# A change to a kernel

A Trainium2 kernel in raw Bass. Each change is traced through the code before it is run; then its result is given, and at the end why.

## The inputs

From the reference program:

~~~python
kernel_name = 'mk_conv_attn_hybrid_d2_conv_nchw384_r4_ec6125'
~~~

The reference program's inputs, by name, type and shape:

~~~text
x: float32 [16, 96, 16, 16]
L0_conv_weight_coord: float32 [1, 4, 2]
L0_conv_radius: float32 [1, 4, 1, 1]
L0_conv_weights: float32 [1, 96, 4]
L1_attn_w_attn: float32 [96, 288]
L1_attn_w_proj: float32 [96, 96]
L1_ffn_W1: float32 [384, 96]
L1_ffn_b1: float32 [384]
L1_ffn_W2: float32 [96, 384]
L1_ffn_b2: float32 [96]
~~~

## The kernel

This version passes the check below. Parts that the changes do not touch are left out, as marked.

~~~python
from contextlib import ExitStack
import numpy as np
import concourse.bass as bass
from concourse import mybir
F32 = mybir.dt.float32
BF16 = mybir.dt.bfloat16
ALU = mybir.AluOpType
ACT = mybir.ActivationFunctionType
AX = mybir.AxisListType
ds = bass.ds
P = 128
B, C, SIDE = 16, 96, 16
T = SIDE * SIDE
NT = T // P
HEADS = 6
HD = C // HEADS
KSIZE = 11
POINTS = 4
PAIRS = B // 2
HID = 4 * C
HC = HID // P
QGROUPS = 5
# ... lines 23 to 26 left out
W1_ROWS = HID // QGROUPS
W2_ROWS = C // QGROUPS
GN_EPS, LN_EPS, Q_EPS, QB = 1e-5, 1e-5, 1e-5, 128.0
NEG = -1e30
SLOTS = [(0, 0), (0, 1), (0, 2), (1, 0), (1, 1), (2, 0)]
KROWS = len(SLOTS) * HD
LN2_COLS = [slice(0, (QGROUPS - 1) * GB * NT), slice((QGROUPS - 1) * GB * NT, QGROUPS * GB * NT)]
RING = 4
# ... lines 35 to 59 left out
def build(nc, x, weight_coord, radius, conv_w, w_attn, w_proj, w1, b1, w2, b2, const, out):
    x_v = x.rearrange("b c h w -> c b (h w)")
    out_v = out.rearrange("b c h w -> c b (h w)")
    with ExitStack() as ctx:
        def sb(name, shape, dt=F32):
            return ctx.enter_context(nc.sbuf_tensor(name, shape, dt))
# ... lines 66 to 69 left out
        tok = sb("tok", [P, B, NT, C])
# ... lines 71 to 79 left out
        ident = sb("ident", [P, P])
# ... lines 81 to 83 left out
        ones = sb("ones", [P, P])
# ... lines 85 to 101 left out
        qr_ring = sb("qr_ring", [P, 2, N_ROPE])
        rest_ring = sb("rest_ring", [C, 2, 2, T])
        parts = sb("parts", [P, B * 3 * 2 * T], BF16)
        v_all = sb("v_all", [P, B, NT, C])
        stack = sb("stack", [P, RING, HEADS, 2, T], BF16)
        x_all = stack[0:C, :, :, :, :].rearrange("p r h s n -> p (r h s n)").bitcast(F32)[:, 0:B * T]
# ... lines 108 to 115 stand in the diff
        ot_ring = sb("ot_ring", [C, 2, T])
        ln2_st = sb("ln2_st", [P, B * NT, 6])
        ln2_mean = sb("ln2_mean", [P, B * NT])
        ln2_tmp = sb("ln2_tmp", [P, 3, B * NT])
        ln2_var = sb("ln2_var", [P, B * NT])
        ln2_rstd = sb("ln2_rstd", [P, B * NT])
        w1_in = sb("w1_in", [P, HC, C])
        w1_b = sb("w1_b", [C, HID])
        w2_in = sb("w2_in", [C, HID])
        w2_b = sb("w2_b", [P, HC, C])
        w_sum = sb("w_sum", [P, 2, QGROUPS])
        w_mean = sb("w_mean", [P, 2, QGROUPS])
        b1_s = sb("b1_s", [P, HC])
        b2_s = sb("b2_s", [C, 1])
        x2_ring = sb("x2_ring", [P, 2, GB * NT, C])
        amax1 = sb("amax1", [P, 2 * HC])
# ... lines 132 to 138 left out
        n_y1 = 2 * HC * HALF
# ... lines 140 to 145 left out
        bank = ctx.enter_context(nc.psum_tensor("bank", [P, 8, 512], F32))
# ... lines 147 to 152 left out
        s_setup = sem("s_setup")
        s_id16 = sem("s_id16")
        s_vones = sem("s_vones")
# ... lines 156 to 168 left out
        s_wsum = sem("s_wsum")
        s_wps = sem("s_wps")
        s_wmean = sem("s_wmean")
        s_wcen = sem("s_wcen")
        s_wsign = sem("s_wsign")
        s_wready = sem("s_wready")
        s_xn = sem("s_xn")
        s_xnt = sem("s_xnt")
        s_xs = sem("s_xs")
        s_cv = sem("s_cv")
        s_tok = sem("s_tok")
# ... lines 180 to 185 left out
        s_lt = sem("s_lt")
        s_qkv = sem("s_qkv")
        s_qk = sem("s_qk")
        s_vc = sem("s_vc")
# ... lines 190 to 194 left out
        s_rest = sem("s_rest")
        s_p1 = sem("s_p1")
        s_p2 = sem("s_p2")
        s_stack = [sem(f"s_stack{i}") for i in range(RING)]
        s_mrow = [sem(f"s_mrow{i}") for i in range(RING)]
        s_sq = sem("s_sq")
        s_max = sem("s_max")
        s_mt = sem("s_mt")
        s_mtc = sem("s_mtc")
# ... lines 204 to 212 left out
        s_ont = sem("s_ont")
        s_ontc = sem("s_ontc")
        s_proj = sem("s_proj")
        s_res = sem("s_res")
        s_l2st = sem("s_l2st")
# ... lines 218 to 245 left out
        def wait(eng, semaphore, count):
            if isinstance(count, int) and count <= 0:
                return
            eng.wait_ge(semaphore, count)
        def wait_apart(eng, semaphore, count):
            if not isinstance(count, int):
# ... lines 252 to 267 stand in the diff
            sp.dma_start(cst[:], const).then_inc(s_small, 16)
            sp.dma_start(x_all[:, 0:4, :], x_v[:, 0:4, :]).then_inc(s_xall[0], 16)
            sp.dma_start(x_all[:, 8:12, :], x_v[:, 8:12, :]).then_inc(s_xall[2], 16)
            for k in range(2):
                sp.dma_start(x_ring[:, k, :, :], x_v[:, 2 * k:2 * k + 2, :]).then_inc(s_xr[k], 16)
            sp.dma_start(wa[:], w_attn).then_inc(s_weights, 16)
            sp.dma_start(wp[:], w_proj).then_inc(s_weights, 16)
            def load_x(i, n0):
                wait(sp, s_cv, n0 - 1 + 2 * i)
                b = 2 * n0 + 4 * i
                sp.dma_start(x_ring[:, n0 % 2, :, :], x_v[:, ds(b, 2), :]).then_inc(s_xr[n0 % 2], 16)
            with sp.Fori(0, PAIRS // 2 - 1) as i:
                for u in range(2):
                    load_x(i, 2 + u)
            sp.wait_ge(s_xn, PAIRS)
            def stack_image(i, n0):
                b, slot = n0 + RING * i, n0 % RING
                wait_apart(sp, s_p0, b + 1)
                wait(sp, s_p1, b + 1)
                wait(sp, s_p2, b + 1)
                wait(sp, s_sk, 3 * (b - RING + 1))
                for r, (kp, qp) in enumerate(SLOTS):
                    q_part = parts[0:C, ds((b * 6 + qp) * T, T)]
# ... lines 291 to 311 stand in the diff
                             out_ring[:, g % 2, :].rearrange("c (b n) -> c b n", b=GB)).then_inc(s_store[g % 2], 16)
            sp.wait_ge(s_out, QGROUPS + 1)
            sp.dma_start(out_v[:, B - 1, :], out_ring[:, 1, 0:T]).then_inc(s_store[1], 16)
            sp.wait_ge(s_store[0], 16 * 3)
            sp.wait_ge(s_store[1], 16 * 3)
        @block.gpsimd
        def _(pool):
            nc.gpsimd.memset(ident[:], 0.0)
# ... lines 320 to 322 left out
            nc.gpsimd.affine_select(out=ident[:], in_=ident[:], compare_op=ALU.not_equal, fill=1.0, base=0,
# ... lines 324 to 326 left out
            nc.gpsimd.memset(ones[:], 1.0).then_inc(s_setup, 1)
# ... lines 328 to 330 left out
            nc.gpsimd.memset(stack[KROWS:KROWS + 1, :, :, 1, :].rearrange("o r h n -> o (r h) n"), 1.0).then_inc(s_kones, 1)
            pool.wait_ge(s_kones, 1)
            nc.gpsimd.memset(v_ring[:], 1.0).then_inc(s_vones, 1)
            def rope(i, n0, u):
# ... lines 335 to 338 left out
                nc.gpsimd.tensor_tensor(rs_tmp[:].rearrange("p (n t) -> p n t", t=2), swapped,
                                        cst[:, O_SIN:O_SIN + N_ROPE].rearrange("p (n t) -> p n t", t=2),
                                        ALU.mult).then_inc(s_rsin, 1)
# ... lines 342 to 344 left out
                nc.gpsimd.tensor_tensor(qr_ring[:, u, :].rearrange("p (k d h) -> p k d h", h=HEADS, d=HD),
                                        rc_ring[:, u, :].rearrange("p (k h d) -> p k d h", h=HEADS, d=HD),
                                        rs_tmp[:].rearrange("p (k h d) -> p k d h", h=HEADS, d=HD),
                                        ALU.add).then_inc(s_rope, 1)
            def third(i, n0, u):
                b = 2 * (n0 + 2 * i) + u
                wait(pool, s_p1, b + 1)
                nc.gpsimd.tensor_tensor(parts_v[:, ds(2 * b, 2), 2, :], rest_ring[:, u], parts_v[:, ds(2 * b, 2), 1, :],
                                        ALU.subtract).then_inc(s_p2, 1)
            def step_a(i, n0):
                if 1 <= n0 <= PAIRS:
                    wait(pool, s_lnvar, n0 + 2 * i)
                    nc.gpsimd.tensor_tensor(ln_rstd[:, (n0 - 1) % 2, :], ln_var[:, (n0 - 1) % 2, :], mhalf[:, 0:4],
                                            ALU.pow).then_inc(s_lnrstd, 1)
                if 2 <= n0 <= PAIRS + 1:
                    rope(i, n0 - 2, 0)
                if n0 >= 3:
                    third(i, n0 - 3, 1)
                if 2 <= n0 <= PAIRS + 1:
                    rope(i, n0 - 2, 1)
                    third(i, n0 - 2, 0)
            run(pool, step_a, **A)
            def step_b(i, n0):
                if n0 >= B:
                    return
                for hp in range(3):
                    wait_apart(pool, s_exp, 3 * (n0 + RING * i) + hp + 1)
# ... lines 372 to 377 stand in the diff
                pool.wait_ge(s_l2var, k + 1)
                nc.gpsimd.tensor_tensor(ln2_rstd[:, cols], ln2_var[:, cols], mhalf[:, cols],
                                        ALU.pow).then_inc(s_l2rstd, 1)
            def second_norm(g):
                pool.wait_ge(s_l2rstd, 1 if g < QGROUPS - 1 else 2)
                wait(pool, s_x2t, 2 * (g - 1))
                cols = slice(GB * NT * g, GB * NT * (g + 1))
                t_g = tok[:, GB * g:GB * (g + 1), :, :].rearrange("p b t c -> p (b t) c")
                nc.gpsimd.tensor_tensor(x2_ring[:, g % 2], t_g, ln2_mean[:, cols].unsqueeze(2).broadcast_to(
                    [P, GB * NT, C]), ALU.subtract).then_inc(s_x2m, 1)
                pool.wait_ge(s_x2m, g + 1)
                nc.gpsimd.tensor_tensor(x2_ring[:, g % 2], x2_ring[:, g % 2], ln2_rstd[:, cols].unsqueeze(
                    2).broadcast_to([P, GB * NT, C]), ALU.mult).then_inc(s_x2, 1)
# ... lines 391 to 407 left out
        def _(act):
            act.dma_start(wc_bc[:], weight_coord.rearrange("o p k -> o (p k)").broadcast_to([P, POINTS * 2])).then_inc(s_small, 16)
            act.dma_start(rad_bc[:], radius.rearrange("o p a b -> o (p a b)").broadcast_to([P, POINTS])).then_inc(s_small, 16)
            act.dma_start(cw_bc[:].rearrange("p c k -> p (c k)"),
                          conv_w.rearrange("o c k -> o (c k)").broadcast_to([P, C * POINTS])).then_inc(s_small, 16)
# ... lines 413 to 423 left out
            nc.scalar.copy(w1_b[:], bank[0:C, 5, 0:HID]).then_inc(s_wcopy, 1)
            act.wait_ge(s_wtr, 2)
            nc.scalar.copy(w2_b[:].rearrange("p k c -> p (k c)"), bank[:, 7, 0:HC * C]).then_inc(s_wcopy, 1)
            def step_a(i, n0):
                j = n0 + 2 * i
                def qkv_out(q, u):
                    b = 2 * q + u
                    wait(act, s_qkv, b + 1)
                    wait(act, s_rope, b - 1)
                    nc.scalar.copy(qk_ring[:, u, :].rearrange("p (t c) -> p t c", t=NT),
                                   bank[:, 5:7, 0:2 * C]).then_inc(s_qk, 1)
                    nc.scalar.copy(v_all[:, ds(b, 1), :, :].rearrange("p o t c -> p (o t) c"),
                                   bank[:, 5:7, 2 * C:3 * C]).then_inc(s_vc, 1)
                def first_parts(u):
                    b = 2 * (j - 2) + u
                    wait(act, s_qkt, b + 1)
                    nc.scalar.copy(parts_v[:, ds(2 * b, 2), 0, :], bank[0:C, 7, :].rearrange("c (s n) -> c s n", s=2)).then_inc(s_p0, 1)
                if 2 <= n0 <= PAIRS + 1:
                    qkv_out(j - 2, 1)
                    first_parts(0)
                if 1 <= n0 <= PAIRS:
                    wait(act, s_xlt, j)
                    wait(act, s_qkv, 2 * j - 4)
                    nc.scalar.copy(lt_ring[:, (n0 - 1) % 2, :], bank[0:C, 4, :]).then_inc(s_lt, 1)
                if n0 < PAIRS:
                    act.wait_ge(s_cv, j + 1)
                    nc.scalar.copy(tok[:, ds(2 * j, 2), :, :],
                                   bank[:, 2 + n0 % 2, 0:NT * 2 * C].rearrange("p (t b c) -> p b t c", t=NT, b=2)
                                   ).then_inc(s_tok, 1)
                if 2 <= n0 <= PAIRS + 1:
                    first_parts(1)
# ... lines 455 to 474 stand in the diff
                    act.wait_ge(s_sk, 3 * b + hp + 1)
                    wait(act, s_pv, b - 1)
                    nc.scalar.activation(pt_ring[:, s, 2 * hp:2 * hp + 2, :], bank[:, 3:5, 0:T + P], ACT.Exp,
                                         scale=float(HD) ** -0.5).then_inc(s_exp, 1)
                if n0 < B:
                    exps(0)
# ... lines 481 to 498 stand in the diff
                    act.wait_ge(s_x2t, 2 * g + half + 1)
                    wait(act, s_f1, 2 * HC * (g - 1))
                    nc.scalar.copy(x2t_ring[:, g % 2, half * HALF:(half + 1) * HALF],
                                   bank[0:C, half, 0:HALF]).then_inc(s_x2c, 1)
            def hidden(g, r):
                act.wait_ge(s_f1, 2 * HC * g + r + 1)
                wait(act, s_h, 2 * (g - 1))
                nc.scalar.activation(y1_ring[:, g % 2, r * HALF:(r + 1) * HALF], bank[:, 2 + r % 2, 0:HALF],
                                     ACT.Identity, bias=b1_s[:, r % HC:r % HC + 1]).then_inc(s_y1, 1)
            def gelu(g, half):
                act.wait_ge(s_clip1, 2 * g + half + 1)
                wait(act, s_f2, 2 * (g - 1))
                cols = slice(half * HC * HALF, (half + 1) * HC * HALF)
# ... lines 512 to 520 left out
            for n in range(C_STEPS):
                for half in range(2):
                    if n < QGROUPS:
                        for r in range(half * HC, (half + 1) * HC):
# ... lines 525 to 532 left out
        def _(dve):
# ... lines 534 to 543 left out
            nc.vector.tensor_scalar(nrinv[:, 1, :], nrinv[:, 0, :], -1.0, None, ALU.mult).then_inc(s_rinv, 1)
            dve.wait_ge(s_rinv, 1)
            dve.wait_ge(s_grid, 2)
            for p in range(POINTS):
                nc.vector.tensor_scalar(grid_t[:, p, 0:SIDE], grid_t[:, p, 0:SIDE], nrinv[:, 1, p:p + 1], None,
                                        ALU.mult)
                nc.vector.tensor_scalar(grid_t[:, p, SIDE:N_GRID], grid_t[:, p, SIDE:N_GRID],
                                        nrinv[:, 1, p:p + 1], 1.0, ALU.mult, ALU.add).then_inc(s_grid2, 1)
            for p in range(POINTS):
# ... lines 553 to 555 left out
                nc.vector.tensor_tensor(toep[:, p].rearrange("p t y x -> p (t y) x"), gx, gy,
                                        ALU.add).then_inc(s_cone, 1)
            for b in range(B):
                if b % 4 == 0:
                    dve.wait_ge(s_xall[b // 4], 16)
                nc.vector.bn_stats(gn_st[:, b, :], x_all[:, b, :]).then_inc(s_gst, 1)
# ... lines 562 to 566 left out
            nc.vector.tensor_scalar(gn_mean[:], bank[0:C, 4, 0:B], 1.0 / GN_GROUP, None, ALU.mult).then_inc(s_gdve, 1)
            dve.wait_ge(s_gdve, 1)
            nc.vector.tensor_tensor(gn_tmp[:, 0, :], gn_mv[:, :, 0], gn_mean[:], ALU.subtract).then_inc(s_gdve, 1)
            dve.wait_ge(s_gdve, 2)
            nc.vector.tensor_tensor(gn_tmp[:, 1, :], gn_tmp[:, 0, :], gn_tmp[:, 0, :], ALU.mult).then_inc(s_rinv, 1)
            dve.wait_ge(s_rinv, 2)
            nc.vector.tensor_tensor(gn_tmp[:, 0, :], gn_tmp[:, 1, :], gn_mv[:, :, 1], ALU.add).then_inc(s_gdve, 1)
            dve.wait_ge(s_gps, 2)
            nc.vector.tensor_scalar(gn_tmp[:, 2, :], bank[0:C, 4, B:2 * B], 1.0 / GN_GROUP, GN_EPS, ALU.mult,
                                    ALU.add).then_inc(s_gdve, 1)
            dve.wait_ge(s_setup, 1)
            nc.vector.tensor_copy(mask16[:], mask[:])
            nc.vector.tensor_copy(ident16[:], ident[:]).then_inc(s_id16, 1)
# ... lines 580 to 589 left out
            def weigh(i, n0):
# ... lines 591 to 597 left out
                last.then_inc(s_xs, 1)
# ... lines 599 to 602 left out
            nc.vector.tensor_reduce(w_sum[0:C, 0, :], w1_b[:, 0:QGROUPS * W1_ROWS].rearrange(
                "c (g r) -> c g r", g=QGROUPS), op=ALU.add, axis=AX.X).then_inc(s_wsum, 1)
            dve.wait_ge(s_wcopy, 2)
            nc.vector.tensor_reduce(w_sum[:, 1, :], w2_b[:, :, 0:QGROUPS * W2_ROWS].rearrange(
                "p k (g r) -> p g k r", g=QGROUPS), op=ALU.add, axis=AX.XY).then_inc(s_wsum, 1)
            def cosines(i, n0, u):
# ... lines 609 to 611 left out
                nc.vector.tensor_tensor(rc_ring[:, u, :], qk_ring[:, u, :], cst[:, O_COS:O_COS + N_ROPE],
                                        ALU.mult).then_inc(s_rcos, 1)
            def second_parts(i, n0, u):
# ... lines 615 to 617 left out
                nc.vector.tensor_tensor(rest_ring[:, u], bank[0:C, 7, :].rearrange("c (s n) -> c s n", s=2),
                                        parts_v[:, ds(2 * b, 2), 0, :], ALU.subtract).then_inc(s_rest, 1)
                dve.wait_ge(s_rest, b + 1)
                nc.vector.tensor_copy(parts_v[:, ds(2 * b, 2), 1, :], rest_ring[:, u]).then_inc(s_p1, 1)
            def step_a(i, n0):
                j = n0 + 2 * i
                if n0 + 1 < PAIRS:
                    normalise(i, n0 + 1)
                if 1 <= n0 <= PAIRS:
                    s = (n0 - 1) % 2
                    wait_apart(dve, s_tok, j)
                    for t in range(4):
                        nc.vector.bn_stats(ln_st[:, s, t, :], tok[:, ds(2 * (j - 1) + t // 2, 1), t % 2, :]
                                           .rearrange("p o c -> p (o c)")).then_inc(s_lnst, 1)
                    wait_apart(dve, s_lnst, 4 * j)
                    for t in range(4):
                        last = nc.vector.bn_aggr(ln_mv[:, s, t, :], ln_st[:, s, t, :])
                    last.then_inc(s_lnmv, 1)
                    dve.wait_ge(s_lnmv, j)
                    nc.vector.tensor_scalar(ln_var[:, s, :], ln_mv[:, s, :, 1], LN_EPS, None,
                                            ALU.add).then_inc(s_lnvar, 1)
                if 2 <= n0 <= PAIRS + 1:
                    cosines(i, n0 - 2, 0)
                if n0 >= 3:
                    second_parts(i, n0 - 3, 1)
                if 1 <= n0 <= PAIRS:
                    s = (n0 - 1) % 2
                    dve.wait_ge(s_lnrstd, j)
                    wait(dve, s_xlt, j - 2)
                    for t in range(4):
                        last = nc.vector.tensor_scalar(
                            xl_ring[:, s, t, :], tok[:, ds(2 * (j - 1) + t // 2, 1), t % 2, :].rearrange(
                                "p o c -> p (o c)"), ln_mv[:, s, t, 0:1], ln_rstd[:, s, t:t + 1],
                            ALU.subtract, ALU.mult)
                    last.then_inc(s_xl, 1)
                if 2 <= n0 <= PAIRS + 1:
                    cosines(i, n0 - 2, 1)
                if n0 + 1 < PAIRS:
                    weigh(i, n0 + 1)
# ... lines 657 to 677 stand in the diff
                if h == 0:
# ... lines 679 to 691 stand in the diff
                dve.wait_ge(s_l2st, cols.stop // NT)
                nc.vector.tensor_tensor(ln2_mean[:, cols], even, odd, ALU.add)
                nc.vector.tensor_tensor(ln2_tmp[:, 0, cols], even, odd, ALU.subtract)
                nc.vector.tensor_tensor(ln2_tmp[:, 1, cols], ln2_st[:, cols, 2], ln2_st[:, cols, 5],
                                        ALU.add).then_inc(s_l2mv, 1)
                dve.wait_ge(s_l2mv, 2 * k + 1)
                nc.vector.tensor_scalar(ln2_mean[:, cols], ln2_mean[:, cols], 0.5, None, ALU.mult)
                nc.vector.tensor_scalar(ln2_tmp[:, 1, cols], ln2_tmp[:, 1, cols], 1.0 / C, LN_EPS, ALU.mult, ALU.add)
                nc.vector.scalar_tensor_tensor(ln2_tmp[:, 2, cols], ln2_tmp[:, 0, cols], 0.25, ln2_tmp[:, 0, cols],
                                               ALU.mult, ALU.mult).then_inc(s_l2mv, 1)
                dve.wait_ge(s_l2mv, 2 * k + 2)
                nc.vector.tensor_tensor(ln2_var[:, cols], ln2_tmp[:, 1, cols], ln2_tmp[:, 2, cols],
                                        ALU.add).then_inc(s_l2var, 1)
            def step_b(i, n0):
                b = n0 + RING * i
# ... lines 707 to 737 stand in the diff
                nc.vector.tensor_scalar(gmax[:, 2:3], gmax[:, 1:2], Q_EPS, None, ALU.add).then_inc(signal[0], 1)
                dve.wait_ge(signal[0], 3 * count - 2)
                nc.vector.reciprocal(gmax[:, 3:4], gmax[:, 2:3]).then_inc(signal[0], 1)
                top = (QB - Q_EPS) / QB
                nc.vector.tensor_scalar(lim[:, 1:2], gmax[:, 2:3], top, None, ALU.mult)
                nc.vector.tensor_scalar(lim[:, 2:3], gmax[:, 2:3], -top, None, ALU.mult).then_inc(signal[0], 1)
                dve.wait_ge(signal[0], 3 * count)
                nc.vector.tensor_scalar(lim[:, 0:1], gmax[:, 3:4], QB, None, ALU.mult).then_inc(signal[1], 1)
            def largest_hidden(g, r):
                dve.wait_ge(s_y1, 2 * HC * g + r + 1)
                return nc.vector.tensor_reduce(amax1[:, r:r + 1], y1_ring[:, g % 2, r * HALF:(r + 1) * HALF],
                                               op=ALU.max, axis=AX.X, apply_absolute_value=True)
            for n in range(C_STEPS):
                if 1 <= n <= QGROUPS:
                    dve.wait_ge(s_sc1, n)
                    for half in range(2):
                        y = y1_ring[:, (n - 1) % 2, half * HC * HALF:(half + 1) * HC * HALF]
                        lim = lim1[:, (n - 1) % 2, :]
                        nc.vector.tensor_scalar(y, y, lim[:, 1:2], lim[:, 2:3], ALU.min, ALU.max).then_inc(s_clip1, 1)
                if n < QGROUPS:
                    for r in range(HC):
# ... lines 759 to 794 left out
            nc.vector.tensor_copy(out_ring[:, 1, 0:T], bank[0:C, 0, 0:T]).then_inc(s_out, 1)
        @block.tensor
        def _(pe):
# ... lines 798 to 811 left out
            def transpose_pair(i, n0):
                j, s = n0 + 2 * i, n0 % 2
                pe.wait_ge(s_xn, j + 1)
                wait(pe, s_xs, j - 1)
# ... lines 816 to 821 left out
            def convolve(i, n0, t, k):
                s = n0 % 2
                dst = bank[:, 2 + s, t * 2 * C:(t + 1) * 2 * C]
# ... lines 825 to 833 left out
            def transpose_qk(i, n0, u):
                b = 2 * (n0 + 2 * i) + u
                pe.wait_ge(s_rope, b + 1)
                wait(pe, s_rest, b)
# ... lines 838 to 842 left out
            def project_qkv(i, n0, u):
                b = 2 * (n0 + 2 * i) + u
                wait(pe, s_qk, b)
                wait(pe, s_vc, b)
# ... lines 847 to 854 left out
            def step_a(i, n0):
                j = n0 + 2 * i
                if n0 < PAIRS:
                    pe.wait_ge(s_xr[n0 % 2], 16 * (n0 // 2 + i + 1))
                    pe.wait_ge(s_xs, j + 1)
                    wait(pe, s_tok, j - 1)
                    convolve(i, n0, 0, 0)
                if n0 + 1 < PAIRS:
                    transpose_pair(i, n0 + 1)
                if 2 <= n0 <= PAIRS + 1:
                    project_qkv(i, n0 - 2, 1)
                if n0 < PAIRS:
                    convolve(i, n0, 0, 1)
                    convolve(i, n0, 1, 0)
                if 2 <= n0 <= PAIRS + 1:
                    transpose_qk(i, n0 - 2, 0)
                if 1 <= n0 <= PAIRS:
                    pe.wait_ge(s_xl, j)
                    wait(pe, s_lt, j - 1)
                    for t in range(4):
                        last = nc.tensor.transpose(bank[0:C, 4, t * P:(t + 1) * P], xl_ring[:, (n0 - 1) % 2, t, :],
                                                   ident[:])
                    last.then_inc(s_xlt, 1)
                if n0 < PAIRS:
                    convolve(i, n0, 1, 1).then_inc(s_cv, 1)
                if 2 <= n0 <= PAIRS + 1:
                    transpose_qk(i, n0 - 2, 1)
                if 1 <= n0 <= PAIRS:
# ... lines 883 to 897 stand in the diff
                    pe.wait_ge(s_stack[slot], 16 * len(SLOTS) * (n0 // RING + i + 1))
                wait(pe, s_max, HEADS * b + h - 2)
                for t in range(NT):
                    first, size = t * P, (t + 1) * P
                    nc.tensor.matmul(bank[:, h % 3, first:first + size],
                                     stack[0:KROWS, slot, h, 0, t * P:(t + 1) * P],
                                     stack[0:KROWS, slot, h, 1, 0:size], start=True, stop=False)
                    last = nc.tensor.matmul(bank[:, h % 3, first + t * P:first + size], ident16[:], mask16[:],
                                            start=False, stop=True)
                last.then_inc(s_sq, 1)
# ... lines 908 to 914 stand in the diff
                    nc.tensor.matmul(bank[:, 3 + e, P:P + T], stack[0:KROWS + 1, slot, h, 1, 0:P],
                                     stack[0:KROWS + 1, slot, h, 0, :], start=True, stop=True)
                    last = nc.tensor.matmul(bank[:, 3 + e, 0:P], stack[0:KROWS + 1, slot, h, 1, P:T],
                                            stack[0:KROWS + 1, slot, h, 0, P:T], start=True, stop=True)
                last.then_inc(s_sk, 1)
            def transpose_max(i, n0):
                b = n0 + RING * i
# ... lines 922 to 928 stand in the diff
                pe.wait_ge(s_v, b + 1)
                wait(pe, s_o, b)
                for g in range(2):
                    for t in range(NT):
                        for e in range(3):
                            h = 3 * g + e
                            rows = slice(2 * HD * e, 2 * HD * (e + 1))
                            w = v_ring[:, s, t, h, :]
                            if t == 0:
                                nc.tensor.matmul(bank[rows, 7, g * T:(g + 1) * T], w, pt_ring[:, s, h, P:P + T],
                                                 start=True, stop=False)
                            else:
                                last = nc.tensor.matmul(bank[rows, 7, g * T + P:(g + 1) * T], w,
                                                        pt_ring[:, s, h, 0:P], start=False, stop=True)
                last.then_inc(s_pv, 1)
            def transpose_o(i, n0):
                b, s = n0 + RING * i, n0 % 2
                pe.wait_ge(s_o, b + 1)
                wait(pe, s_mtc, b + 3 if n0 + 2 < B else B)
                wait(pe, s_on, b)
                for t in range(NT):
                    for g in range(2):
                        k = 2 * t + g
                        last = nc.tensor.transpose(bank[:, 5, k * C:(k + 1) * C],
                                                   o_ring[:, s, g * T + t * P:g * T + (t + 1) * P], ident[0:C, 0:C])
                last.then_inc(s_otr, 1)
            def transpose_norm(i, n0):
                b = n0 + RING * i
                pe.wait_ge(s_on, b + 1)
                wait(pe, s_res, b)
                for t in range(NT):
                    last = nc.tensor.transpose(bank[0:C, 6, t * P:(t + 1) * P], o_norm[:, t, :], ident[:])
                last.then_inc(s_ont, 1)
            def project_out(i, n0):
                b, s = n0 + RING * i, n0 % 2
                pe.wait_ge(s_ontc, b + 1)
                for t in range(NT):
# ... lines 966 to 992 stand in the diff
            pe.wait_ge(s_wready, 1)
            def transpose_x2(g):
                pe.wait_ge(s_x2, g + 1)
                for half in range(2):
                    wait(pe, s_x2c, 2 * (g - 1) + half + 1)
                    for t in range(3):
                        last = nc.tensor.transpose(bank[0:C, half, t * P:(t + 1) * P], x2_ring[:, g % 2, 3 * half + t, :],
                                                   ident[:])
                    last.then_inc(s_x2t, 1)
            def first_product(g, r):
                half, k = r // HC, r % HC
                pe.wait_ge(s_x2c, 2 * g + half + 1)
                wait(pe, s_y1, 2 * HC * g + r - 1)
                nc.tensor.matmul(bank[:, 2 + r % 2, 0:HALF], w1_b[:, k * P:(k + 1) * P],
                                 x2t_ring[:, g % 2, half * HALF:(half + 1) * HALF],
                                 start=True, stop=True).then_inc(s_f1, 1)
            def second_product(g, half):
                pe.wait_ge(s_h, 2 * g + half + 1)
                wait(pe, s_y2, 2 * (g - 1) + half + 1)
                for k in range(HC):
                    r = half * HC + k
                    last = nc.tensor.matmul(bank[0:C, 4 + half, 0:HALF], w2_b[:, k, :],
                                            h_ring[:, g % 2, r * HALF:(r + 1) * HALF],
                                            start=(k == 0), stop=(k == HC - 1))
# ... lines 1017 to 1064 left out
~~~

## The check

Each version is built for the chip and then run in the instruction-level simulator with its race detector on. The run must end, and the outputs must be finite and agree with the reference within bounds. A version can fail by a data race, a semaphore race, a deadlock, NaN or inf, wrong values, a read of memory that it has not written, or a refusal by the build. The simulator fills memory that was never written with NaN and refuses most reads of bytes that still belong to an earlier tile.

## Change 1, to the kernel above

~~~diff
--- before.py
+++ after.py
@@ -108,8 +108,8 @@
         x_all = x_all.rearrange("c (b n) -> c b n", b=B)
         v_ring = sb("v_ring", [P, 2, NT, HEADS, 2 * HD])
         pt_ring = sb("pt_ring", [P, 2, HEADS, T + P])
-        nmax = sb("nmax", [P, 2, HEADS * NT])
-        nmax_t = sb("nmax_t", [HEADS * NT, 2, P], BF16)
+        nmax = sb("nmax", [P, 2, NT, HEADS])
+        nmax_t = sb("nmax_t", [HEADS, 2, T], BF16)
         o_ring = sb("o_ring", [C, 2, 2 * T])
         rsum = sb("rsum", [P, NT * HEADS])
         o_norm = sb("o_norm", [P, NT, C])
@@ -252,16 +252,16 @@
                 eng.compute_val(count)
             eng.wait_ge(s_ident, 1)
             wait(eng, semaphore, count)
-        def run(eng, step, first, unroll, laps, last):
-            for n in range(first):
+        def run(eng, step, first, unroll, laps, last, start=0):
+            for n in range(start, first):
                 step(0, n)
             with eng.Fori(0, laps) as i:
                 for u in range(unroll):
                     step(i, first + u)
             for n in range(first + unroll * laps, last):
                 step(0, n)
-        A = dict(first=3, unroll=2, laps=2, last=PAIRS + 3)
-        BB = dict(first=2, unroll=RING, laps=3, last=B + 1)
+        A = dict(first=3, unroll=2, laps=2, last=PAIRS)
+        BB = dict(start=2, first=2, unroll=RING, laps=3, last=B + 2)
         C_STEPS = QGROUPS + 2
         @block.sync
         def _(sp):
@@ -291,21 +291,11 @@
                     src = bass.AP(q_part.tensor, q_part.offset, [q_part.ap[0], [(3 + kp - qp) * T, 2], [1, T]])
                     dst = stack[r * HD:(r + 1) * HD, slot, :, :, :].rearrange("d h s n -> d (h s n)")
                     sp.dma_start(dst, src).then_inc(s_stack[slot], 16)
-            def max_row(i, n0):
-                b, slot = n0 + RING * i, n0 % RING
-                wait(sp, s_mtc, b + 1)
-                for t in range(NT):
-                    dst = stack[KROWS:KROWS + 1, slot, :, 0, t * P:(t + 1) * P]
-                    sp.dma_start(dst, nmax_t[t * HEADS:(t + 1) * HEADS, n0 % 2, :]).then_inc(s_mrow[slot], 16)
-            for n in range(3):
+            for n in range(RING):
                 stack_image(0, n)
-            max_row(0, 0)
-            def step_b(i, n0):
-                if n0 + 1 < B:
-                    max_row(i, n0 + 1)
-                if n0 + 3 < B:
-                    stack_image(i, n0 + 3)
-            run(sp, step_b, first=1, unroll=RING, laps=3, last=B + 1)
+            with sp.Fori(0, B // RING - 1) as i:
+                for n in range(RING):
+                    stack_image(i, RING + n)
             for g in range(QGROUPS):
                 sp.wait_ge(s_out, g + 1)
                 sp.dma_start(out_v[:, g * GB:(g + 1) * GB, :],
@@ -372,6 +362,10 @@
                     v = pt_ring[:, n0 % 2, 2 * hp:2 * hp + 2, 0:2 * P]
                     nc.gpsimd.affine_select(out=v, in_=v, compare_op=ALU.is_ge, fill=0.0, base=0,
                                             pattern=[[0, 2], [0, 2], [1, P]], channel_multiplier=-1).then_inc(s_sel, 1)
+            for n in range(3):
+                step_a(0, PAIRS + n)
+                if n:
+                    step_b(0, n - 1)
             run(pool, step_b, **BB)
             def second_rstd(k):
                 cols = LN2_COLS[k]
@@ -455,20 +449,23 @@
                 if 1 <= n0 <= PAIRS:
                     qkv_out(j - 1, 0)
             run(act, step_a, **A)
-            act.wait_ge(s_wcen, 2)
-            nc.scalar.activation(w1_b[:, 0:QGROUPS * W1_ROWS], w1_b[:, 0:QGROUPS * W1_ROWS], ACT.Sign)
-            nc.scalar.activation(w2_b[:, :, 0:QGROUPS * W2_ROWS], w2_b[:, :, 0:QGROUPS * W2_ROWS],
-                                 ACT.Sign).then_inc(s_wsign, 1)
             def max_out(i, n0):
                 b = n0 + RING * i
                 wait(act, s_mt, b + 1)
                 prev = (n0 - 2) % RING
-                wait(act, s_mrow[prev], 16 * NT * ((n0 - 2) // RING + i + 1))
-                nc.scalar.copy(nmax_t[:, n0 % 2, :], bank[0:HEADS * NT, 5, 3 * P:4 * P]).then_inc(s_mtc, 1)
-            max_out(0, 0)
+                wait(act, s_mrow[prev], 16 * ((n0 - 2) // RING + i + 1))
+                nc.scalar.copy(nmax_t[:, n0 % 2, :].rearrange("h (t n) -> h t n", t=NT),
+                               bank[0:HEADS, 4:6, 3 * P:4 * P]).then_inc(s_mtc, 1)
+                act.wait_ge(s_mtc, b + 1)
+                dst = stack[KROWS:KROWS + 1, n0 % RING, :, 0, :]
+                act.dma_start(dst, nmax_t[:, n0 % 2, :]).then_inc(s_mrow[n0 % RING], 16)
             def step_b(i, n0):
                 b = n0 + RING * i
                 s = n0 % 2
+                if n0 >= 2:
+                    wait(act, s_ont, b - 1)
+                    wait(act, s_proj, b - 2)
+                    nc.scalar.copy(ot_ring[:, s, :], bank[0:C, 6, 0:T]).then_inc(s_ontc, 1)
                 if n0 + 1 < B:
                     max_out(i, n0 + 1)
                 def exps(hp):
@@ -481,18 +478,23 @@
                     nc.scalar.copy(v_ring[:, s, :, :, 0:HD].rearrange("p t h d -> p (t h) d"),
                                    v_all[:, ds(b, 1), :, :].rearrange("p o t (h d) -> p (o t h) d", d=HD)
                                    ).then_inc(s_v, 1)
-                if n0 >= 1:
+                if 1 <= n0 <= B:
                     wait(act, s_pv, b)
                     wait(act, s_otr, b - 2)
                     nc.scalar.copy(o_ring[:, 1 - s, :], bank[0:C, 7, :]).then_inc(s_o, 1)
                 if n0 < B:
                     exps(1)
                     exps(2)
-                if n0 >= 1:
-                    wait(act, s_ont, b)
-                    wait(act, s_proj, b - 2)
-                    nc.scalar.copy(ot_ring[:, 1 - s, :], bank[0:C, 6, 0:T]).then_inc(s_ontc, 1)
             act.wait_ge(s_vones, 1)
+            step_a(0, PAIRS)
+            act.wait_ge(s_wcen, 2)
+            nc.scalar.activation(w1_b[:, 0:QGROUPS * W1_ROWS], w1_b[:, 0:QGROUPS * W1_ROWS], ACT.Sign)
+            nc.scalar.activation(w2_b[:, :, 0:QGROUPS * W2_ROWS], w2_b[:, :, 0:QGROUPS * W2_ROWS],
+                                 ACT.Sign).then_inc(s_wsign, 1)
+            max_out(0, 0)
+            for n in range(2):
+                step_a(0, PAIRS + 1 + n)
+                step_b(0, n)
             run(act, step_b, **BB)
             def channel_major(g):
                 for half in range(2):
@@ -657,21 +659,6 @@
                 if 2 <= n0 <= PAIRS + 1:
                     second_parts(i, n0 - 2, 0)
             run(dve, step_a, **A)
-            dve.wait_ge(s_wps, 1)
-            nc.vector.tensor_scalar(w_mean[0:C, 0, :], bank[0:C, 7, 0:QGROUPS], 1.0 / (W1_ROWS * C), None, ALU.mult)
-            nc.vector.tensor_scalar(w_mean[:, 1, :], bank[:, 7, QGROUPS:2 * QGROUPS], 1.0 / (W2_ROWS * HID), None,
-                                    ALU.mult).then_inc(s_wmean, 1)
-            dve.wait_ge(s_wmean, 1)
-            v1 = w1_b[:, 0:QGROUPS * W1_ROWS].rearrange("c (g r) -> c g r", g=QGROUPS)
-            nc.vector.tensor_tensor(v1, v1, w_mean[0:C, 0, :].unsqueeze(2).broadcast_to([C, QGROUPS, W1_ROWS]),
-                                    ALU.subtract).then_inc(s_wcen, 1)
-            for k in range(HC):
-                v2 = w2_b[:, k, 0:QGROUPS * W2_ROWS].rearrange("p (g r) -> p g r", g=QGROUPS)
-                last = nc.vector.tensor_tensor(
-                    v2, v2, w_mean[:, 1, :].unsqueeze(2).broadcast_to([P, QGROUPS, W2_ROWS]), ALU.subtract)
-            last.then_inc(s_wcen, 1)
-            nc.vector.memset(w1_b[:, QGROUPS * W1_ROWS:HID], 0.0)
-            nc.vector.memset(w2_b[:, :, QGROUPS * W2_ROWS:C], 0.0).then_inc(s_wready, 1)
             def maxima(i, n0, h):
                 b = n0 + RING * i
                 dve.wait_ge(s_sq, HEADS * b + h + 1)
@@ -679,13 +666,10 @@
                     wait(dve, s_mt, b - 1)
                 for t in range(NT):
                     first = t * P
-                    last = nc.vector.tensor_reduce(nmax[:, n0 % 2, HEADS * t + h:HEADS * t + h + 1],
+                    last = nc.vector.tensor_reduce(nmax[:, n0 % 2, t, h:h + 1],
                                                    bank[:, h % 3, first:first + (t + 1) * P],
                                                    op=ALU.max, axis=AX.X, negate=True)
                 last.then_inc(s_max, 1)
-            for n in range(2):
-                for h in range(HEADS):
-                    maxima(0, n, h)
             def second_stats(k):
                 cols = LN2_COLS[k]
                 even, odd = ln2_st[:, cols, 1], ln2_st[:, cols, 4]
@@ -707,31 +691,60 @@
                 if n0 == B:
                     second_stats(0)
                 if n0 + 2 < B:
-                    for h in range(4):
+                    for h in range(2):
                         maxima(i, n0 + 2, h)
-                if n0 >= 1:
+                if n0 >= 2:
+                    dve.wait_ge(s_proj, b - 1)
+                    t_b = tok[:, ds(b - 2, 1), :, :].rearrange("p o t c -> p (o t) c")
+                    nc.vector.tensor_tensor(t_b, bank[:, 6, T:T + NT * C].rearrange("p (t c) -> p t c", t=NT), t_b,
+                                            ALU.add).then_inc(s_res, 1)
+                if n0 + 2 < B:
+                    for h in range(2, 4):
+                        maxima(i, n0 + 2, h)
+                if n0 >= 2:
+                    wait_apart(dve, s_res, b - 1)
+                    for t in range(NT):
+                        last = nc.vector.bn_stats(
+                            ln2_st[:, ds(2 * (b - 2) + t, 1), :].rearrange("p o k -> p (o k)"),
+                            tok[:, ds(b - 2, 1), t, :].rearrange("p o c -> p (o c)"))
+                    last.then_inc(s_l2st, 1)
+                if 1 <= n0 <= B:
                     dve.wait_ge(s_otr, b)
                     o = bank[:, 5, 0:4 * C].rearrange("p (n k) -> p n k", k=2 * HD)
                     nc.vector.reciprocal(rsum[:], o[:, :, HD]).then_inc(s_rsum, 1)
+                if n0 + 2 < B:
+                    maxima(i, n0 + 2, 4)
+                if 1 <= n0 <= B:
                     dve.wait_ge(s_rsum, b)
                     wait(dve, s_ont, b - 1)
                     nc.vector.tensor_tensor(o_norm[:].rearrange("p t (h d) -> p (t h) d", d=HD), o[:, :, 0:HD],
                                             rsum[:].unsqueeze(2).broadcast_to([P, NT * HEADS, HD]),
                                             ALU.mult).then_inc(s_on, 1)
                 if n0 + 2 < B:
-                    for h in range(4, HEADS):
-                        maxima(i, n0 + 2, h)
-                if n0 >= 1:
-                    dve.wait_ge(s_proj, b)
-                    t_b = tok[:, ds(b - 1, 1), :, :].rearrange("p o t c -> p (o t) c")
-                    nc.vector.tensor_tensor(t_b, bank[:, 6, T:T + NT * C].rearrange("p (t c) -> p t c", t=NT), t_b,
-                                            ALU.add).then_inc(s_res, 1)
-                    wait_apart(dve, s_res, b)
-                    for t in range(NT):
-                        last = nc.vector.bn_stats(
-                            ln2_st[:, ds(2 * (b - 1) + t, 1), :].rearrange("p o k -> p (o k)"),
-                            tok[:, ds(b - 1, 1), t, :].rearrange("p o c -> p (o c)"))
-                    last.then_inc(s_l2st, 1)
+                    maxima(i, n0 + 2, 5)
+            step_a(0, PAIRS)
+            for n in range(2):
+                for h in range(HEADS):
+                    maxima(0, n, h)
+            step_a(0, PAIRS + 1)
+            dve.wait_ge(s_wps, 1)
+            nc.vector.tensor_scalar(w_mean[0:C, 0, :], bank[0:C, 3, 0:QGROUPS], 1.0 / (W1_ROWS * C), None, ALU.mult)
+            nc.vector.tensor_scalar(w_mean[:, 1, :], bank[:, 3, QGROUPS:2 * QGROUPS], 1.0 / (W2_ROWS * HID), None,
+                                    ALU.mult).then_inc(s_wmean, 1)
+            dve.wait_ge(s_wmean, 1)
+            v1 = w1_b[:, 0:QGROUPS * W1_ROWS].rearrange("c (g r) -> c g r", g=QGROUPS)
+            nc.vector.tensor_tensor(v1, v1, w_mean[0:C, 0, :].unsqueeze(2).broadcast_to([C, QGROUPS, W1_ROWS]),
+                                    ALU.subtract).then_inc(s_wcen, 1)
+            for k in range(HC):
+                v2 = w2_b[:, k, 0:QGROUPS * W2_ROWS].rearrange("p (g r) -> p g r", g=QGROUPS)
+                last = nc.vector.tensor_tensor(
+                    v2, v2, w_mean[:, 1, :].unsqueeze(2).broadcast_to([P, QGROUPS, W2_ROWS]), ALU.subtract)
+            last.then_inc(s_wcen, 1)
+            nc.vector.memset(w1_b[:, QGROUPS * W1_ROWS:HID], 0.0)
+            nc.vector.memset(w2_b[:, :, QGROUPS * W2_ROWS:C], 0.0).then_inc(s_wready, 1)
+            step_b(0, 0)
+            step_a(0, PAIRS + 2)
+            step_b(0, 1)
             run(dve, step_b, **BB)
             second_stats(1)
             def bounds(gmax, lim, signal, count):
@@ -883,15 +896,6 @@
                     pe.wait_ge(s_lt, j)
                     project_qkv(i, n0 - 1, 0)
             run(pe, step_a, **A)
-            pe.wait_ge(s_rest, B)
-            pe.wait_ge(s_tok, PAIRS)
-            pe.wait_ge(s_id16, 1)
-            pe.wait_ge(s_vones, 1)
-            pe.wait_ge(s_setup, 1)
-            pe.wait_ge(s_wsum, 2)
-            nc.tensor.matmul(bank[0:C, 7, 0:QGROUPS], ones[0:C, 0:C], w_sum[0:C, 0, :], start=True, stop=True)
-            nc.tensor.matmul(bank[:, 7, QGROUPS:2 * QGROUPS], ones[:], w_sum[:, 1, :], start=True,
-                             stop=True).then_inc(s_wps, 1)
             def scores_q(i, n0, h):
                 b, slot = n0 + RING * i, n0 % RING
                 if h == 0:
@@ -908,7 +912,7 @@
             def scores_k(i, n0, hp):
                 b, slot = n0 + RING * i, n0 % RING
                 if hp == 0:
-                    pe.wait_ge(s_mrow[slot], 16 * NT * (n0 // RING + i + 1))
+                    pe.wait_ge(s_mrow[slot], 16 * (n0 // RING + i + 1))
                 wait(pe, s_exp, 3 * b + hp)
                 for e in range(2):
                     h = 2 * hp + e
@@ -922,7 +926,9 @@
                 pe.wait_ge(s_max, HEADS * (b + 1))
                 wait(pe, s_mtc, b)
                 wait(pe, s_on, b - 2)
-                nc.tensor.transpose(bank[0:HEADS * NT, 5, 3 * P:4 * P], nmax[:, n0 % 2, :], ident[:]).then_inc(s_mt, 1)
+                for t in range(NT):
+                    last = nc.tensor.transpose(bank[0:HEADS, 4 + t, 3 * P:4 * P], nmax[:, n0 % 2, t, :], ident[:])
+                last.then_inc(s_mt, 1)
             def weighted_values(i, n0):
                 b, s = n0 + RING * i, n0 % 2
                 pe.wait_ge(s_sel, 3 * (b + 1))
@@ -966,27 +972,45 @@
                     last = nc.tensor.matmul(bank[:, 6, T + t * C:T + (t + 1) * C], ot_ring[:, s, t * P:(t + 1) * P],
                                             wp[:], start=True, stop=True)
                 last.then_inc(s_proj, 1)
-            for n in range(2):
-                for h in range(HEADS):
-                    scores_q(0, n, h)
-            transpose_max(0, 0)
-            pe.wait_ge(s_wmean, 1)
             def step_b(i, n0):
                 if n0 + 1 < B:
                     transpose_max(i, n0 + 1)
                 for hp in range(3):
                     if n0 < B:
                         scores_k(i, n0, hp)
+                    if n0 >= 2 and hp == 0:
+                        project_out(i, n0 - 2)
                     if n0 + 2 < B:
                         for h in (2 * hp, 2 * hp + 1):
                             scores_q(i, n0 + 2, h)
-                    if n0 >= 1 and hp == 0:
+                    if 1 <= n0 <= B and hp == 0:
                         weighted_values(i, n0 - 1)
-                    if n0 >= 1 and hp == 1:
+                    if 1 <= n0 <= B and hp == 1:
                         transpose_o(i, n0 - 1)
-                if n0 >= 1:
+                if 1 <= n0 <= B:
                     transpose_norm(i, n0 - 1)
-                    project_out(i, n0 - 1)
+            step_a(0, PAIRS)
+            pe.wait_ge(s_xs, PAIRS)
+            pe.wait_ge(s_tok, PAIRS)
+            pe.wait_ge(s_id16, 1)
+            pe.wait_ge(s_vones, 1)
+            pe.wait_ge(s_setup, 1)
+            pe.wait_ge(s_wsum, 2)
+            nc.tensor.matmul(bank[0:C, 3, 0:QGROUPS], ones[0:C, 0:C], w_sum[0:C, 0, :], start=True, stop=True)
+            nc.tensor.matmul(bank[:, 3, QGROUPS:2 * QGROUPS], ones[:], w_sum[:, 1, :], start=True,
+                             stop=True).then_inc(s_wps, 1)
+            for n in range(2):
+                for h in range(HEADS):
+                    scores_q(0, n, h)
+            pe.wait_ge(s_lt, PAIRS)
+            transpose_max(0, 0)
+            step_a(0, PAIRS + 1)
+            pe.wait_ge(s_wmean, 1)
+            step_b(0, 0)
+            step_a(0, PAIRS + 2)
+            pe.wait_ge(s_vc, B)
+            pe.wait_ge(s_rest, B)
+            step_b(0, 1)
             run(pe, step_b, **BB)
             pe.wait_ge(s_res, B)
             pe.wait_ge(s_wsign, 1)
~~~

### Trace

1. The hunks in order.
- `nmax` becomes `[P, 2, NT, HEADS]`; `nmax_t` becomes `[HEADS, 2, T]`.
- `run` gains `start`. `A` now ends at `last=PAIRS`; `BB` starts at 2 and ends at B+2.
- Sync: `max_row` is gone; `stack_image` runs 4 + 3·4 times.
- Pool: tail `step_a(0, PAIRS+n)` interleaved with `step_b` 0 and 1.
- ACT: `max_out` reads banks 4 and 5 and issues the max-row DMA on `s_mrow`, 16 per image. The `ot_ring` copy moves one step later. The Sign block now sits between `step_a(0, PAIRS)` and `step_a(0, PAIRS+1)`.
- DVE: residual and stats lag by two; the weight block (`s_wps`, `s_wmean`, `s_wcen`, `s_wready`), now in bank 3, follows `step_a(0, PAIRS+1)`.
- PE: the `s_mrow` count changes; `transpose_max` writes banks 4 and 5; `project_out` is delayed; the tail order is new.

2. Shapes: does the new max layout still match? `nmax[:, s, t, :]` is 128×6, and its transpose fills `bank[0:6, 4+t, 384:512]`. ACT reads `bank[0:6, 4:6, 384:512]`, which is 6×2×128, into a `(t n)` row of 256. The DMA moves 6×256 elements into one stack row of 6×256. Counts agree, bf16 to bf16 on an ACT queue, so no cast is needed. Space falls or stays level.

3. Trip counts: with PAIRS=8, `run` with `A` does `step_a` 0..2, then 2 laps of 2 (effective 3..6), then `range(7, 8)`, which is 7. Steps 8, 9 and 10 are explicit on each of the four engines. `BB` does nothing before 2, covers 2..13 in the loop, then `range(14, 18)`; steps 0 and 1 are explicit. Inside, `n0 <= B` guards the parts that would act on image 16. No step is lost or doubled.

4. `s_mrow`: each image adds 16 on its slot, once per 4 images. `scores_k` waits for `16 * (n0 // RING + i + 1)`; for image 5 (i=0, n0=5) that is 32, for slot 1's second DMA. In `max_out`, the wait on the slot of image b−2 protects `nmax_t[:, n0 % 2]`. `act.wait_ge(s_mtc, b + 1)` comes before the DMA issue, so the copy has completed. The count closes.

5. Residual lag: `project_out(b−2)` waits `s_ontc >= b-1`, and ACT step b makes that copy from `s_ont >= b-1`, incremented by `transpose_norm` in PE step b−1. DVE then waits `s_proj >= b-1`. At b=17 this serves image 15. `transpose_norm(b−1)` waits for `s_res >= b-1`, which DVE gives in step b after `project_out(b−2)`. No circle there.

6. Bank sharing: may `transpose_max` meet an ACT access in bank 4 or 5? The Trainium skill's PSUM page says two engines in one bank and quadrant collide even at different columns. At PE step b, `transpose_max(b+1)` writes bank 4 columns 384:512 on partitions 0:6 after `s_max`, `s_mtc >= b+1` and `s_on >= b-1`. ACT's last `exps` for image b−1 reads `bank[:, 3:5, 0:T + P]`; PE first waits for its `s_exp` in `scores_k(b, 0)`, after the transpose. The printed lines leave that pair unordered, and the first case, `transpose_max(0, 0)` in bank 5 beside ACT's `qkv_out(7, 0)` in banks 5 and 6, has only `s_lt` before it, which ACT raises earlier. The columns are disjoint, so a bank conflict is possible, depending on timing.

7. The tail order of ACT against DVE: can each reach what the other waits for? ACT runs `step_a(0, 8)`, then `act.wait_ge(s_wcen, 2)`, then Sign, `max_out(0, 0)`, then `step_a(0, 9)`. DVE runs `step_a(0, 8)`, 12 `maxima`, `step_a(0, 9)`, and only then `dve.wait_ge(s_wps, 1)` and the two `s_wcen` increments. So ACT enters step 9 only after DVE has left step 9.

8. What does DVE step 9 need from ACT? Here n0=9 gives `cosines(i, 7, 0)`, `second_parts(i, 6, 1)`, `cosines(i, 7, 1)` and `second_parts(i, 7, 0)`.
- `cosines(7, 0)` reads `qk_ring[:, 0]` of b=14. ACT wrote it in step 8 by `qkv_out(j - 1, 0)` with j=8. Available.
- `second_parts(6, 1)` is b=13. ACT step 8 does `first_parts(1)` with j−2=6, b=13. Available.
- `cosines(7, 1)` reads `qk_ring[:, 1]` of b=15. ACT writes it in `qkv_out(j - 2, 1)` with j−2=7, hence j=9: step 9.
- `second_parts(7, 0)` subtracts `parts_v[:, ds(28, 2), 0, :]` of b=14. Its writer is `first_parts(0)` with j−2=7: ACT step 9 again.

9. Does the missing data hold DVE? The waits of `cosines` and `second_parts` fall in left-out lines 609–611 and 615–617. The data dependencies themselves are printed: both read what ACT produces, and `s_qk` and `s_p0` are the increments attached to those writes. In the earlier order both engines ran all of `step_a` before the weight block, so such waits could be met. With them, DVE stands in `cosines(7, 1)` needing `s_qk` at 16 while ACT has raised it to 15.

10. Could another engine release ACT? `s_wcen` is incremented only in the DVE block. PE reaches `s_wps` after step 8 and `s_wsum`, so that part is met. PE then goes through `scores_q`, `transpose_max(0, 0)` and `step_a(0, 9)`, where `project_qkv(7, 1)` waits `s_qk >= 15` and passes. `transpose_qk(7, 1)` waits `pe.wait_ge(s_rope, b + 1)` = 16, which needs Pool's rope on the cosines of b=15. PE and Pool therefore stop too. The circle is ACT → `s_wcen` → DVE → `s_qk` → ACT, on every schedule.

11. Forecast: the cyclic wait in the tail is certain once the dependence in step 8 is waited for, as correct operation of the earlier version requires. The bank overlap of step 6 is only possible, and its steady-state cases lie beyond the stop. The run is expected to hang before any output is stored.

Verdict before the run: it deadlocks (chance of passing: 4 in 100).

### Result

The version failed with a data race.

~~~text
PsumBankConflict: PSUM bank conflict (core 0): PE WRITE(bank) and the earlier Activation READ(bank) both use PSUM bank 5, partitions 0-31, and nothing orders them: the earlier instruction is Activation instruction #75 and engine PE is only synchronized with Activation instructions through #72.
Prior Instruction I-955 : ACT TensorCopy out=[dt.float32@v_all_set+2688:[[3072, 128], [1, 192]]] in=[dt.float32@bank_set+2752:[[4096, 128], [512, 2], [1, 96]]]  update:S[s_vc]++1
Current Instruction I-3086 :  PE Matmult out=[dt.float32@bank_set+2944:[[4096, 6], [1, 128]]] in=[dt.float32@ident_set:[[128, 128], [1, 128]], dt.float32@nmax_set+6:[[24, 128], [1, 6]]] start_tensor_calc=True stop_tensor_calc=True is_transpose=True tile_size=(128, 32) tile_position=(0, 0)  update:S[s_mt]++1
~~~

## Trying a fix

Step 6 found it: PE I-3086 is `transpose_max(0, 0)`, t=1, bank 5; Activation #75, I-955, is `qkv_out(7, 0)`'s v copy (2688 = 14·192, image 14). `s_lt` reaches only #72. PE needs `s_vc` at 15; other bank 4 and 5 pairs and steps 7–10's circle need mending.

~~~diff
--- before.py
+++ after.py
@@ -488,12 +488,12 @@
             act.wait_ge(s_vones, 1)
             step_a(0, PAIRS)
+            max_out(0, 0)
+            for n in range(2):
+                step_a(0, PAIRS + 1 + n)
+                step_b(0, n)
             act.wait_ge(s_wcen, 2)
             nc.scalar.activation(w1_b[:, 0:QGROUPS * W1_ROWS], w1_b[:, 0:QGROUPS * W1_ROWS], ACT.Sign)
             nc.scalar.activation(w2_b[:, :, 0:QGROUPS * W2_ROWS], w2_b[:, :, 0:QGROUPS * W2_ROWS],
                                  ACT.Sign).then_inc(s_wsign, 1)
-            max_out(0, 0)
-            for n in range(2):
-                step_a(0, PAIRS + 1 + n)
-                step_b(0, n)
             run(act, step_b, **BB)
             def channel_major(g):
@@ -927,4 +927,5 @@
                 wait(pe, s_mtc, b)
                 wait(pe, s_on, b - 2)
+                wait(pe, s_exp, 3 * (b - 1))
                 for t in range(NT):
                     last = nc.tensor.transpose(bank[0:HEADS, 4 + t, 3 * P:4 * P], nmax[:, n0 % 2, t, :], ident[:])
@@ -976,4 +977,5 @@
                 if n0 + 1 < B:
                     transpose_max(i, n0 + 1)
+                    wait(pe, s_mtc, n0 + 2 + RING * i)
                 for hp in range(3):
                     if n0 < B:
@@ -1003,11 +1005,12 @@
                 for h in range(HEADS):
                     scores_q(0, n, h)
-            pe.wait_ge(s_lt, PAIRS)
+            pe.wait_ge(s_vc, B - 1)
             transpose_max(0, 0)
+            pe.wait_ge(s_mtc, 1)
             step_a(0, PAIRS + 1)
             pe.wait_ge(s_wmean, 1)
+            pe.wait_ge(s_vc, B)
             step_b(0, 0)
             step_a(0, PAIRS + 2)
-            pe.wait_ge(s_vc, B)
             pe.wait_ge(s_rest, B)
             step_b(0, 1)
~~~

`s_vc` at 15 covers #75. The `s_mtc` waits put `max_out`'s reads before PE writes banks 4 and 5 again; `s_exp` at 3(b-1) covers the last `exps`. Moving Sign behind ACT step 9 opens the circle of step 10. Each new wait is met by work PE issued earlier. The risk is a further unordered pair in the interleaved tail or behind left-out lines, and the extra loop waits' register use. Chance of passing: 77 in 100.

The patched version passed the check.

The pass shows that the patched order satisfies the check; it was not run on a chip. It cures the fault with order on the conflicting reads and keeps both banks. `scores_k` gives up overlap with the next `max_out`, and Sign its early place. Putting both `t` rows in bank 5, as before, would spare bank 4's waits, but would take back the new layout and its single max-row DMA per image. The circle rests on left-out waits, and no run tested a hunk alone.

## Why change 1 failed

Rule: by the message and the Trainium skill's PSUM page, bank and quadrant decide, even at disjoint columns. On a chip, accesses that overlap in time would bring a collision error and wrong read data; whether these would overlap is not run.

Before the change `pe.wait_ge(s_rest, B)` stood ahead of every `transpose_max`; it likely rests on ACT's last `first_parts`, queued after all V copies.

The trace in hindsight. Step 6 called this pair "possible, depending on timing", and step 11 ranked the hang above it. The checker objects to missing order, not to an observed overlap, so its report was certain once PE reached the instruction. It does so before the hang: DVE issues the twelve `maxima` before its `step_a(0, PAIRS + 1)`, and PE issues `transpose_max(0, 0)` before its own. That order is printed, so step 11's ranking is the false step behind the verdict. Step 2's "Space falls or stays level" is false too, without bearing on the result: `nmax_t` grows from 2·128 to 2·256 bf16 values per partition, 512 to 1024 bytes.

The circle of steps 7 to 10 is likely a real second fault, but no run reached it. The patched version lacks it, since ACT's `step_a(0, PAIRS + 1)` precedes `act.wait_ge(s_wcen, 2)`. Step 6's steady case in bank 4 also looks unordered in the failing version, and step 6 missed a further pair there: `max_out(b+1)` reads bank 4 while `scores_k(b, 0)` writes it. The patched version orders both.

To carry over. When a change moves a PSUM write ahead of a tail of another engine's steps, check which of that engine's accesses, reads and writes alike, to the same bank and quadrant the remaining waits cover. Rank an unordered pair by whether its instruction is reached before a suspected hang, not by likely timing.
